# A change to a kernel

A Trainium2 kernel in raw Bass. Each change is traced through the code before it is run; then its result is given, and at the end why.

## The inputs

From the reference program:

~~~python
kernel_name = 'mk_gnn_resnorm_d1_gnn_r64_184bc8'
_drawn_inputs = setup_inputs
def setup_inputs(seed: int=0):
    np.random.seed(seed)
    _w = jnp.asarray
    def _rec_inputs():
        import jax
        import jax.numpy as jnp
        _gk = jax.random.key(seed)
        x = -0.0003713 + 1 * jax.random.normal(jax.random.fold_in(_gk, 1), (50000, 256), jnp.float32)
        src = jax.random.randint(jax.random.fold_in(_gk, 2), (25000,), 0, 50000, jnp.int32)
        dst = jnp.minimum((50000 * jax.random.uniform(jax.random.fold_in(_gk, 3), (25000,)) ** 2.0).astype(jnp.int32), 49999)
        _o = jnp.argsort(dst, stable=True)
        src = src[_o]
        dst = dst[_o]
        return (x, src, dst)
    x, src, dst = _rec_inputs()
    def _L0_gnn_setup():
        import jax, jax.numpy as jnp
        import numpy as np
        N = 50000
        E = 500000
        D = 256
        key = jax.random.key(seed)
        ks = jax.random.split(key, 12)
        s = 0.02
        x = jax.random.normal(ks[0], (N, D), dtype=jnp.float32)
        edge_index = jax.random.randint(ks[1], (2, E), 0, N, dtype=jnp.int64)
        W1 = jax.random.normal(ks[2], (D, 2 * D), dtype=jnp.float32) * s
        b1 = jax.random.normal(ks[3], (D,), dtype=jnp.float32) * s
        W2 = jax.random.normal(ks[4], (D, D), dtype=jnp.float32) * s
        b2 = jax.random.normal(ks[5], (D,), dtype=jnp.float32) * s
        w_ih = jax.random.normal(ks[6], (3 * D, D), dtype=jnp.float32) * s
        w_hh = jax.random.normal(ks[7], (3 * D, D), dtype=jnp.float32) * s
        b_ih = jax.random.normal(ks[8], (3 * D,), dtype=jnp.float32) * s
        b_hh = jax.random.normal(ks[9], (3 * D,), dtype=jnp.float32) * s
        gamma = jnp.ones((D,), dtype=jnp.float32)
        beta = jnp.zeros((D,), dtype=jnp.float32)
        return {'x': x, 'edge_index': edge_index, 'W1': W1, 'b1': b1, 'W2': W2, 'b2': b2, 'w_ih': w_ih, 'w_hh': w_hh, 'b_ih': b_ih, 'b_hh': b_hh, 'gamma': gamma, 'beta': beta}
    _L0_gnn_all = _L0_gnn_setup()
    _L0_gnn_in = {k: v for k, v in _L0_gnn_all.items() if k in ('W1', 'b1', 'W2', 'b2', 'w_ih', 'w_hh', 'b_ih', 'b_hh', 'gamma', 'beta')}
    del _L0_gnn_all
    return {'x': x, 'src': src, 'dst': dst, 'L0_gnn_W1': _L0_gnn_in['W1'], 'L0_gnn_b1': _L0_gnn_in['b1'], 'L0_gnn_W2': _L0_gnn_in['W2'], 'L0_gnn_b2': _L0_gnn_in['b2'], 'L0_gnn_w_ih': _L0_gnn_in['w_ih'], 'L0_gnn_w_hh': _L0_gnn_in['w_hh'], 'L0_gnn_b_ih': _L0_gnn_in['b_ih'], 'L0_gnn_b_hh': _L0_gnn_in['b_hh'], 'L0_gnn_gamma': _L0_gnn_in['gamma'], 'L0_gnn_beta': _L0_gnn_in['beta']}
def setup_inputs(seed=0):
    import zlib
    import numpy as np
    out = dict(_drawn_inputs(seed))
    spreads = {'L0_gnn_gamma': (1.0, 0.2), 'L0_gnn_beta': (0.0, 0.1)}
    factors = {'L0_gnn_W1': 7.12,
     'L0_gnn_b1': 8.0,
     'L0_gnn_W2': 6.92,
     'L0_gnn_b2': 8.0,
     'L0_gnn_w_ih': 6.696,
     'L0_gnn_b_ih': 5.35,
     'L0_gnn_b_hh': 8.0}
    for name, (base, spread) in spreads.items():
        noise = np.random.default_rng([zlib.crc32(name.encode()), seed]).standard_normal(out[name].shape)
        drawn = base * np.exp(spread * noise) if base else spread * noise
        out[name] = jnp.asarray(drawn.astype(out[name].dtype))
    for name, factor in factors.items():
        out[name] = (out[name] * factor).astype(out[name].dtype)
    return out
~~~

## The kernel

This version passes the check below. Parts that the changes do not touch are left out, as marked.

~~~python
from contextlib import ExitStack
import numpy as np
import concourse.bass as bass
from concourse import mybir
P = 128
D = 256
KC = D // P
G3 = 3 * D
NODES = 50000
EDGES = 25000
BLOCKS = 392
PAIRS = BLOCKS // 2
NODES_PAD = BLOCKS * P
TILES = 196
EDGES_PAD = TILES * P
QUAD = 4
SPAN = QUAD * P
LAG = 2 * QUAD
QU = 4
TURNS = PAIRS // QU
XE = 4
EU = 4
LOC = G3
HALF = G3 + 4
ROW = 2 * HALF
SLOTS = P - 2
# ... lines 27 to 29 left out
T_LOW = 8
CODE_EXP = 127 + 10 - 24
EPS_LN = 1e-5
EPS_CNT = 1e-8
C_IDENT, C_LOWER, C_UPTO, C_IOTA = 0, P, 2 * P, 3 * P
# ... lines 35 to 52 left out
def gnn_layer(nc, x, xt, src, dst, w1t, b1, w2, b2, wiht, whht, bih, bhh, gamma, beta, consts, out):
    f32, f32r, i32 = mybir.dt.float32, mybir.dt.float32r, mybir.dt.int32
# ... lines 55 to 57 left out
    with ctx:
        def sb(name, shape, dt=f32, until=ctx):
            return until.enter_context(nc.sbuf_tensor(name, shape, dt))
        def sem(name):
            return ctx.enter_context(nc.semaphore(name))
# ... lines 63 to 66 left out
        counts = nc.dram_tensor("counts", [2, BLOCKS * P], f32, kind="Internal").ap()
        cst = sb("cst", [P, C_ALL])
        ident = cst[:, C_IDENT:C_IDENT + P]
# ... lines 70 to 73 left out
        srci, dsti = sb("srci", [P, TILES], i32), sb("dsti", [P, TILES], i32)
        blkf, locf, ranks = (sb(n, [P, TILES]) for n in ("blkf", "locf", "ranks"))
        slot_row = sb("slot_row", [P, BLOCKS], i32)
        slot_used = sb("slot_used", [P, BLOCKS])
        rcount = sb("rcount", [P, BLOCKS])
        whh = sb("whh", [P, KC, G3])
        bias_hn = sb("bias_hn", [P, D], f32r)
# ... lines 81 to 86 stand in the diff
        levels = sb("levels", [1, 1], i32)
        early = ExitStack()
        before, put = sb("before", [P, ROW], f32r, until=early), sb("put", [P, ROW], f32r, until=early)
        total = sb("total", [P, 2, G3], until=early)
        bias_c, bias_gate = sb("bias_c", [P, G3], until=early), sb("bias_gate", [P, G3], until=early)
        edges_of, at_least_1 = sb("edges_of", [P, BLOCKS], until=early), sb("at_least_1", [P, BLOCKS], until=early)
        count_rows = sb("count_rows", [P, 4, 2, P], until=early)
# ... lines 94 to 104 stand in the diff
        rank = sb("rank", [P, 2], until=early)
        picked = sb("picked", [P, BLOCKS], fp16, until=early)
        setup = ExitStack()
        stage = sb("stage", [P, 2 * KC, D], until=setup)
# ... lines 109 to 129 stand in the diff
        uu, yy = sb("uu", [P, QU, 2 * D]), sb("yy", [P, QU, 2 * D])
        pn = [ctx.enter_context(nc.psum_tensor(f"banks{i}", [P, 2, 2, 512], f32)) for i in range(2)]
        pe_t, p_cum = pn[0][:, 0, 0, :], pn[0][:, 0, 1, :]
        p_tab, p_cnt = pn[0][:, 1, 0, :], pn[0][:, 1, 1, :]
        p_hid, p_g = pn[1][:, 0, :, :], pn[1][:, 1, :, :]
        ld_e, ld_c, ld_w1, ld_w = sem("ld_e"), sem("ld_c"), sem("ld_w1"), sem("ld_w")
        idx_ready, w1_hi, w1_ready = sem("idx_ready"), sem("w1_hi"), sem("w1_ready")
        b2_ready, wc_mm, wc_hi, wc_lo = sem("b2_ready"), sem("wc_mm"), sem("wc_hi"), sem("wc_lo")
        rb_mm, rb_cp, rb_step, rb_ready = sem("rb_mm"), sem("rb_cp"), sem("rb_step"), sem("rb_ready")
        cn_ready, cn_mm, cn_cp, cn_put = sem("cn_ready"), sem("cn_mm"), sem("cn_cp"), sem("cn_put")
        idx_now = sem("idx_now")
        got_src, got_dst, e_stored = sems("got_src", XE), sems("got_dst", XE), sems("e_stored", EU)
        e_xt, e_hi, e_lo = sem("e_xt"), sem("e_hi"), sem("e_lo")
        e_hid, e_sil, e_sh, e_sl = sems("e_hid", KC), sems("e_sil", KC), sems("e_sh", KC), sems("e_sl", KC)
        e_g, e_gh, e_gl, e_loc = sems("e_g", 2), sems("e_gh", 2), sems("e_gl", 2), sem("e_loc")
        e_oh, e_cum, e_rank, e_one, e_tab = (sem(n) for n in ("e_oh", "e_cum", "e_rank", "e_one", "e_tab"))
        pool_passed, dve_passed, sp_passed = sem("pool_passed"), sem("dve_passed"), sem("sp_passed")
        t_step, tab_ready, rc_step, rc_ready = sem("t_step"), sem("tab_ready"), sem("rc_step"), sem("rc_ready")
        node_const, mg_zero = sem("node_const"), sem("mg_zero")
        lv_top, lv_row, lv_ready = sem("lv_top"), sem("lv_row"), sem("lv_ready")
        v_init, v_cn = sem("v_init"), sem("v_cn")
        v_zero, v_oh, v_tab, v_step, v_rows = (sem(n) for n in ("v_zero", "v_oh", "v_tab", "v_step", "v_rows"))
# ... lines 152 to 157 left out
        S = {n: sem(n) for n in names}
        def need(eng, s, value):
            if not isinstance(value, int) or value > 0:
                eng.wait_ge(s, value)
        def need_apart(eng, passed, s, value):
            need(eng, s, value)
            eng.sem_inc(passed)
# ... lines 165 to 168 left out
        def quad(g, u):
            return g * 2 + u // QUAD
        def has_tile(g, u):
            return not isinstance(g, int) or 0 <= slot(g, u) < TILES
        def has_quad(g, u):
# ... lines 174 to 187 stand in the diff
            return q // 2 + 1 if isinstance(q, int) else (q - u) // 2 + u // 2 + 1
        def node_turns(eng, parts, first, last):
            def step(q, u):
                for part, lag in parts:
                    if not isinstance(q, int) or 0 <= q + lag < PAIRS:
                        part(q + lag, (u + lag) % QU)
            head = QU * (-(min(lag for _, lag in parts) // QU) + 1)
            tail = PAIRS - QU * -(-max(lag for _, lag in parts) // QU)
            for q in range(first, head):
                step(q, q % QU)
            with eng.Fori(head // QU, tail // QU) as g:
                for u in range(QU):
                    step(g * QU + u, u)
            for q in range(tail, PAIRS + last):
                step(q, q % QU)
        block = ctx.enter_context(nc.Block())
        W_LOADS = 12
# ... lines 205 to 210 stand in the diff
            sp.dma_start(dsti[:, :], dst.rearrange("(p t) -> p t", p=P)).then_inc(ld_e, 16)
# ... lines 212 to 228 stand in the diff
            def store_messages(g, u):
                g, u = ago(g, u, LAG)
                if has_tile(g, u):
                    t = slot(g, u)
                    sp.wait_ge(e_gl[0], t + 1)
                    sp.wait_ge(e_gl[1], t + 1)
                    sp.wait_ge(e_loc, t + 1)
# ... lines 236 to 254 stand in the diff
                        sp.dma_start(sums[h][bass.ds(q * P, P), :], put[:, :].bitcast(f32)).then_inc(v_put, 16)
                        need_apart(sp, sp_passed, v_put, q * 32 + (16 * h + 16))
                sp.wait_ge(cn_put, 32 * len(CHUNKS))
                with sp.Fori(0, n_levels) as lv:
                    with sp.Fori(0, PAIRS) as q:
                        for h in range(2):
                            n = lv * BLOCKS + q * 2 + h
                            sp.dma_start(before[:, :].bitcast(f32), sums[h][bass.ds(q * P, P), :]).then_inc(v_prev, 16)
                            need_apart(sp, sp_passed, v_add, n + 1)
                            sp.dma_start(sums[h][bass.ds(q * P, P), :], put[:, :].bitcast(f32)).then_inc(v_put, 16)
# ... lines 265 to 287 left out
        def gather(dst_tile, table, rows, done, bound=None):
# ... lines 289 to 293 left out
        def _(pool):
            last_row = pool.to_reg(EDGES_PAD - 1)
            pool.wait_ge(ld_e, 32)
            def gather_edges(t0, turn_no, side):
# ... lines 298 to 300 left out
                nc.gpsimd.tensor_copy(src_now[:, side, :], srci[:, bass.ds(t0, XE)]).then_inc(idx_now, 1)
                nc.gpsimd.tensor_copy(dst_now[:, side, :], dsti[:, bass.ds(t0, XE)]).then_inc(idx_now, 1)
                pool.wait_ge(idx_now, 2 * turn_no + 2)
                for u in range(XE):
                    need_apart(pool, pool_passed, e_xt, t0 + (u - XE + 1))
                    gather(xsrc[:, u, :], src_now[:, side, u:u + 1], x, got_src[u])
                    gather(xdst[:, u, :], dst_now[:, side, u:u + 1], x, got_dst[u])
            E_TURNS = TILES // XE
            gather_edges(0, 0, 0)
            nc.gpsimd.memset(halves[:, :], -0.5).then_inc(node_const, 1)
# ... lines 311 to 320 stand in the diff
                    nc.gpsimd.tensor_copy(rows_now[:, 2 * u:2 * u + 4], slot_row[:, bass.ds(2 * q, 4)])\
                        .then_inc(idx_now, 1)
                    pool.wait_ge(idx_now, 2 * E_TURNS + duo(q, u))
                def gather_rows(q, u):
                    if u % 2 == 0 and not summed:
                        copy_rows(q, u)
                    for h in range(2):
                        to = mg[:, u, h, :].bitcast(f32)
                        need_apart(pool, pool_passed, S[f"n_sg{h}"], q - QU + 1)
                        if summed:
                            nc.gpsimd.dma_start(to, sums[h][bass.ds(q * P, P), :])\
                                .then_inc(got_m[2 * u + h], 16)
# ... lines 333 to 339 stand in the diff
                        .then_inc(S["n_xb"], 1)
                def inv_std1(q, u):
                    if u % 2 == 1:
                        pool.wait_ge(S["n_v1"], duo(q, u))
                        need(pool, S["n_u"], q - QU + 1)
# ... lines 345 to 347 left out
                            in1=halves[:, :], op=ALU.pow).then_inc(S["n_r1"], 1)
                def inv_std2(q, u):
                    pool.wait_ge(S["n_v2"], q + 1)
# ... lines 351 to 357 stand in the diff
            with pool.If(n_levels > 1):
                with pool.Fori(0, n_levels) as lv:
                    with pool.Fori(0, BLOCKS) as b:
                        n = lv * BLOCKS + b
                        pool.wait_ge(v_rows, lv + 1)
# ... lines 363 to 367 left out
                pool.wait_ge(tab_ready, 2)
# ... lines 369 to 372 left out
        def _(act):
# ... lines 374 to 392 left out
            def edge_message_hi(g, u, part):
                t = slot(g, u)
                n0, n1 = ((0, 2 * D), (2 * D, G3))[part]
# ... lines 396 to 398 left out
            def edge_slot(g, u):
# ... lines 400 to 407 left out
            for n in range(QUAD):
                edge_slot(0, n)
            for i in range(KC):
                act.wait_ge(wc_mm, i + 1)
                for c, (n0, n1) in enumerate(((0, 2 * D), (2 * D, G3))):
                    nc.scalar.activation(wsh[:, i, n0:n1], (p_hid, p_g)[i][:, c, 0:n1 - n0], ACT.Copy).then_inc(wc_hi, 1)
# ... lines 414 to 424 stand in the diff
                nc.scalar.activation(rz[:, u % 2, h, :], pn[u % 2][:, h, 0, :], ACT.Sigmoid).then_inc(S[f"n_rz{h}"], 1)
            def gates0(q, u):
                gates(q, u, 0)
# ... lines 428 to 435 left out
            def tanh(q, u):
                act.wait_ge(S["n_npre"], q + 1)
                need(act, S["n_xn"], q - 1)
                nc.scalar.activation(nt[:, u % 2, :], npre[:, u % 2, :], ACT.Tanh).then_inc(S["n_tanh"], 1)
            def last_norm(q, u):
                act.wait_ge(S["n_nmr"], q + 1)
                need(act, n_stored[u], 16 * nth(q, u))
                for h in range(2):
                    last = nc.scalar.activation(yy[:, u, h * D:(h + 1) * D], uu[:, u, h * D:(h + 1) * D],
                                                ACT.Identity, bias=nmr[:, u, h:h + 1], scale=rs2[:, u, h:h + 1])
                last.then_inc(S["n_y"], 1)
            def squares(q, u):
                act.wait_ge(S["n_nm2"], q + 1)
                need(act, S["n_v2"], q - QU + 1)
                need(act, n_stored[u], 16 * nth(q, u))
                for h in range(2):
# ... lines 452 to 461 stand in the diff
        def _(dve):
            dve.wait_ge(ld_e, 32)
            dve.wait_ge(ld_c, 16)
# ... lines 465 to 468 left out
            nc.vector.tensor_copy(blocks[:, :], cst[:, C_BLOCK:C_BLOCK + BLOCKS]).then_inc(idx_ready, 1)
            nc.vector.tensor_scalar(iota1[:, :], cst[:, C_IOTA:C_IOTA + P], 1.0, None, ALU.add).then_inc(idx_ready, 1)
            nc.vector.tensor_scalar(pairi[:, :], srci[:, :], 8, None, ALU.arith_shift_right).then_inc(idx_ready, 1)
            nc.vector.tensor_scalar(parity[:, :], srci[:, :], 1, None, ALU.bitwise_and).then_inc(idx_ready, 1)
            nc.vector.tensor_scalar(place[:, :], srci[:, :], 1, None, ALU.arith_shift_right).then_inc(idx_ready, 1)
            nc.vector.memset(ones[:, :].bitcast(f32), 1.0).then_inc(idx_ready, 1)
            nc.vector.memset(ranks[:, :], 0.0).then_inc(idx_ready, 1)
# ... lines 476 to 480 left out
            nc.vector.scalar_tensor_tensor(out=blkf[:, :], in0=pairf[:, :], scalar=2.0, in1=parityf[:, :],
                                           op0=ALU.mult, op1=ALU.add).then_inc(idx_ready, 1)
            nc.vector.tensor_scalar(locf[:, :], loci[:, :], 1.0, None, ALU.add).then_inc(idx_ready, 1)
            dve.wait_ge(idx_ready, N_IDX)
# ... lines 485 to 494 stand in the diff
                dve.wait_ge(e_hi, t + 1)
                need(dve, e_hid[1], k - 1)
                nc.vector.tensor_tensor(el[at], pe_t.rearrange("p (c e) -> p c e", c=2 * KC), eh[at].bitcast(f32),
                                        ALU.subtract).then_inc(e_lo, 1)
            def edge_block(g, u):
                t = slot(g, u)
                need(dve, e_tab, t - 1)
# ... lines 502 to 528 left out
            def edge_message_lo(g, u, part):
                t = slot(g, u)
                n0, n1 = ((0, 2 * D), (2 * D, G3))[part]
# ... lines 532 to 537 left out
            def edge_slot(g, u):
# ... lines 539 to 545 left out
                if u % 2 == 1 and has_quad(*ago(g, u, QUAD)):
# ... lines 547 to 549 left out
                    edge_local(g, u)
                    edge_message_lo(g, u, 0)
                    edge_message_lo(g, u, 1)
# ... lines 553 to 589 stand in the diff
                nc.vector.tensor_scalar(low, code, 13, T_LOW - 1, ALU.arith_shift_right, ALU.bitwise_and)\
# ... lines 591 to 628 stand in the diff
                nc.vector.memset(put[:, :].bitcast(f32), 0.0).then_inc(v_zero, 1)
                dve.wait_ge(v_zero, 1)
                nc.vector.tensor_copy(put[:, LOC:LOC + 1], cst[:, C_PART:C_PART + 1]).then_inc(v_zero, 1)
                dve.wait_ge(v_cn, 1)
                for r in range(2):
                    for c in range(len(CHUNKS)):
                        last = nc.vector.tensor_scalar(count_rows[:, c, r, :], cst[:, C_IOTA:C_IOTA + P], float(SLOTS + r),
                                                       None, ALU.is_equal)
                    last.then_inc(v_zero, 1)
                def first_sums(b, stored):
# ... lines 639 to 646 left out
                    nc.vector.tensor_copy(put[:, 0:G3], total[:, 1, :]).then_inc(v_acc, 1)
                    dve.wait_ge(v_acc, b * 3 + 3)
                    nc.vector.tensor_tensor(put[:, HALF:HALF + G3], total[:, 1, :], put[:, 0:G3].bitcast(f32),
                                            ALU.subtract).then_inc(v_init, 1)
# ... lines 651 to 653 left out
                with dve.Fori(0, n_levels) as lv:
                    with dve.Fori(0, TILES) as t:
                        dve.wait_ge(v_tab, lv * TILES + t + 1)
                        nc.vector.tensor_scalar(ohb[:, 0, :], blocks[:, :], blkf[:, bass.ds(t, 1)], None,
                                                ALU.is_equal).then_inc(v_oh, 1)
                        nc.vector.tensor_scalar(oha[:, 0, :], slots[:, :], ranks[:, bass.ds(t, 1)],
# ... lines 660 to 666 stand in the diff
                        n = lv * BLOCKS + b
                        dve.wait_ge(v_got, n * 16 + 16)
                        nc.vector.tensor_scalar(oh[:, 0, 0, :], iota1[:, :], mg[:, 0, 0, LOC:LOC + 1].bitcast(f32),
                                                slot_used[:, bass.ds(b, 1)], ALU.is_equal, ALU.mult)\
# ... lines 671 to 676 left out
                        dve.wait_ge(v_acc, n * 3 + (3 * BLOCKS + 1))
# ... lines 678 to 686 left out
            def one_hot(q, u):
                for h in range(2):
                    need(dve, S[f"n_sg{h}"], q - QU + 1)
                    dve.wait_ge(got_m[2 * u + h], 16 * (nth(q, u) + 1))
                    last = nc.vector.tensor_scalar(oh[0:SLOTS, u, h, :], iota1[0:SLOTS, :],
# ... lines 692 to 740 left out
            def var_eps2(q, u):
# ... lines 742 to 749 left out
            def stats1(q, u):
                dve.wait_ge(S["n_xn"], q + 1)
                for h in range(2):
                    last = nc.vector.bn_stats(st1[:, u, h, :], xn[:, u, h * D:(h + 1) * D])
                last.then_inc(S["n_s1"], 1)
            def aggregate1(q, u):
                need_apart(dve, dve_passed, S["n_s1"], q + 1)
                for h in range(2):
                    last = nc.vector.bn_aggr(ag1[:, u, h, :], st1[:, u, h, :])
                last.then_inc(S["n_a1"], 1)
            def var_eps1(q, u):
                if u % 2 == 1:
# ... lines 762 to 770 stand in the diff
                return nc.tensor.matmul(out_, lhsT, rhs, start=start, stop=stop, skip_group_check=skip)
            pe.wait_ge(ld_c, 16)
            pe.wait_ge(idx_ready, N_IDX)
            def edge_transpose(g, u):
                t, nth_ = slot(g, u), quad(g, u) + 1
                pe.wait_ge(got_src[u % XE], 16 * nth_)
                pe.wait_ge(got_dst[u % XE], 16 * nth_)
                need(pe, e_lo, t)
                for c in range(2 * KC):
                    tile = (xsrc if c < KC else xdst)[:, u % XE, (c % KC) * P:(c % KC + 1) * P]
                    last = nc.tensor.transpose(pe_t[:, c * P:(c + 1) * P], tile, ident)
                last.then_inc(e_xt, 1)
# ... lines 783 to 807 left out
            def edge_project(g, u):
# ... lines 809 to 812 left out
                for part, (n0, n1) in enumerate(((0, 2 * D), (2 * D, G3))):
                    need(pe, e_gl[part], t)
                    o = p_g[:, part, 0:n1 - n0]
                    for m in range(KC):
# ... lines 817 to 819 left out
                        last = mm(o, l, wsh[:, m, n0:n1], False, m == KC - 1, True)
                    last.then_inc(e_g[part], 1)
            def edge_slot(g, u):
# ... lines 823 to 832 left out
            for n in range(QUAD):
                edge_slot(0, n)
            pe.wait_ge(ld_w, 16 * W_LOADS)
            for i in range(KC):
                for c, (n0, n1) in enumerate(((0, 2 * D), (2 * D, G3))):
                    for o in range(KC):
                        last = mm((p_hid, p_g)[i][:, c, 0:n1 - n0], w2s[:, o, i * P:(i + 1) * P], wih[:, o, n0:n1],
# ... lines 840 to 873 stand in the diff
            with pe.If(n_levels > 1):
                pe.sem_inc(v_tab)
                pe.sem_inc(v_sum)
                with pe.Fori(0, n_levels) as lv:
                    def level_tile(t, first):
                        pe.wait_ge(v_oh, (lv * TILES + t) * 2 + 2)
                        mm(p_tab[:, 0:BLOCKS], oha[:, 0, :], ohb[:, 0, :], first, True, True).then_inc(v_tab, 1)
# ... lines 881 to 883 left out
                    with pe.Fori(0, BLOCKS) as b:
                        pe.wait_ge(v_one, lv * BLOCKS + b + 1)
# ... lines 886 to 910 left out
def kernel(x, src, dst, L0_gnn_W1, L0_gnn_b1, L0_gnn_W2, L0_gnn_b2, L0_gnn_w_ih, L0_gnn_w_hh,
# ... lines 912 to 931 left out
    for name, a in ins.items():
        arrays[f"in_{name}"] = a
        args.append(nc.dram_tensor(f"in_{name}", a.shape, mybir.dt.from_np(a.dtype), kind="ExternalInput").ap())
    args.append(nc.dram_tensor("out_y", (NODES_PAD, D), mybir.dt.float32, kind="ExternalOutput").ap())
# ... lines 936 to 938 left out
~~~

## The check

Each version is built for the chip and then run in the instruction-level simulator with its race detector on. The run must end, and the outputs must be finite and agree with the reference within bounds. A version can fail by a data race, a semaphore race, a deadlock, NaN or inf, wrong values, a read of memory that it has not written, or a refusal by the build. The simulator fills memory that was never written with NaN and refuses most reads of bytes that still belong to an earlier tile.

## Change 1, to the kernel above

~~~diff
--- before.py
+++ after.py
@@ -81,6 +81,7 @@
         bias_rows = sb("bias_rows", [P, ROW], f32r)
         ones = sb("ones", [P, P], f32r)
         gammab, betab = sb("gammab", [P, D]), sb("betab", [P, 2 * D])
+        warm = sb("warm", [P, 1])
         rows_now = sb("rows_now", [P, 2 * QU], i32)
         halves = sb("halves", [P, 4])
         top, levf, levi = sb("top", [P, 1]), sb("levf", [1, 1]), sb("levi", [1, 1], i32)
@@ -94,11 +95,11 @@
         slot_bits, slot_parts = sb("slot_bits", [P, 3, BLOCKS], i32, until=early), sb("slot_parts", [P, 4, BLOCKS], until=early)
         eh, el = (sb(n, [P, 2, 2 * KC, SPAN], f32r, until=early) for n in ("eh", "el"))
         sil = sb("sil", [P, KC, SPAN], until=early)
+        w1h, w1l = (sb(n, [P, 2 * KC, D], f32r, until=early) for n in ("w1h", "w1l"))
+        xsrc, xdst = (sb(n, [P, XE, D], until=early) for n in ("xsrc", "xdst"))
         silh, sill = (sb(n, [P, 2, KC, SPAN], f32r, until=early) for n in ("silh", "sill"))
-        w1h, w1l = (sb(n, [P, 2 * KC, D], f32r, until=early) for n in ("w1h", "w1l"))
         wsh, wsl = sb("wsh", [P, KC, G3], f32r, until=early), sb("wsl", [P, KC, G3], f32r, until=early)
         b1s = sb("b1s", [P, KC], until=early)
-        xsrc, xdst = (sb(n, [P, XE, D], until=early) for n in ("xsrc", "xdst"))
         src_now, dst_now = sb("src_now", [P, 2, XE], i32, until=early), sb("dst_now", [P, 2, XE], i32, until=early)
         ohb, oha = sb("ohb", [P, 2, BLOCKS], fp16, until=early), sb("oha", [P, 2, P], fp16, until=early)
         ohl = sb("ohl", [P, 2, P], fp16, until=early)
@@ -109,21 +110,19 @@
         w2s, b2s = sb("w2s", [P, KC, D], until=setup), sb("b2s", [P, KC], until=setup)
         b2b = sb("b2b", [P, KC, P], until=setup)
         wih = sb("wih", [P, KC, G3], until=setup)
-        brow = sb("brow", [1, 6 * D], until=setup)
         parity, place, pairi, loci = (sb(n, [P, TILES], i32, until=setup) for n in ("parity", "place", "pairi", "loci"))
         pairf, parityf = sb("pairf", [P, TILES], until=setup), sb("parityf", [P, TILES], until=setup)
-        b_hi, b_lo = sb("b_hi", [P, D], f32r, until=setup), sb("b_lo", [P, D], until=setup)
-        c_hi, c_lo = sb("c_hi", [P, G3], f32r, until=setup), sb("c_lo", [P, G3], until=setup)
         setup.close()
         msg = sb("msg", [P, EU, ROW], f32r, until=early)
         early.close()
         xs, xts = sb("xs", [P, QU, 2 * D]), sb("xts", [P, QU, 2 * D])
         xb, xn = sb("xb", [P, QU, 2 * D]), sb("xn", [P, QU, 2 * D])
+        nt, diff, zd = (sb(n, [P, 2, 2 * D]) for n in ("nt", "diff", "zd"))
         mg = sb("mg", [P, QU, 2, ROW], f32r)
         oh = sb("oh", [P, QU, 2, P], f32r)
         rz = sb("rz", [P, 2, 2, 2 * D])
         rhn, npre = sb("rhn", [P, 2, 2, D]), sb("npre", [P, 2, 2 * D])
-        nt, diff, zd, tg = (sb(n, [P, 2, 2 * D]) for n in ("nt", "diff", "zd", "tg"))
+        tg = sb("tg", [P, 2, 2 * D])
         st1, ag1 = sb("st1", [P, QU, 2, 6]), sb("ag1", [P, QU, 2, 2])
         usum, nm2, sq2 = (sb(n, [P, QU, 2]) for n in ("usum", "nm2", "sq2"))
         ve1, ve2, rs1, rs2, nmr = (sb(n, [P, QU, 2]) for n in ("ve1", "ve2", "rs1", "rs2", "nmr"))
@@ -174,14 +173,18 @@
             return not isinstance(g, int) or 0 <= quad(g, u) < TILES // QUAD
         EDGE_SLOTS = TILES + LAG
         EDGE_HEAD = 12
-        def edge_slots(eng, part, first=0):
+        def edge_slots(eng, part, first=0, also=None):
             for n in range(first, EDGE_HEAD):
                 part(n // 8, n % 8)
+                if also is not None:
+                    also(n)
             with eng.Fori(1, TILES // 8 - 1) as g:
                 for v in range(8):
                     part(g + (4 + v) // 8, (4 + v) % 8)
             for n in range(TILES - 8, EDGE_SLOTS):
                 part(n // 8, n % 8)
+                if also is not None:
+                    also(n)
         def nth(q, u):
             return (q if isinstance(q, int) else q - u) // QU + (0 if isinstance(q, int) else u // QU)
         def duo(q, u):
@@ -205,6 +208,10 @@
         N_IDX = 16
         RB_STEPS = 9
         CHUNKS = ((0, P), (P, 2 * P), (2 * P, 3 * P), (3 * P, BLOCKS))
+        def store_counts(eng, c):
+            b0, b1 = CHUNKS[c]
+            eng.dma_start(counts[:, b0 * P:b1 * P].rearrange("r (b l) -> b r l", l=P),
+                          count_rows[0:b1 - b0, c, :, :]).then_inc(cn_put, 16)
         @block.sync
         def _(sp):
             sp.dma_start(srci[:, :], src.rearrange("(p t) -> p t", p=P)).then_inc(ld_e, 16)
@@ -212,17 +219,16 @@
             sp.dma_start(cst[:, :], consts).then_inc(ld_c, 16)
             sp.dma_start(stage[:, :, :], w1t.rearrange("(k p) n -> p k n", p=P)).then_inc(ld_w1, 16)
             row = "(a n) -> a n"
-            more = [(wih[:, :, :], wiht.rearrange("(k p) n -> p k n", p=P)),
-                    (w2s[:, :, :], w2.rearrange("(k p) n -> p k n", p=P)),
-                    (brow[:, 0:3 * D], bih.rearrange(row, a=1)),
-                    (brow[:, 3 * D:6 * D], bhh.rearrange(row, a=1)),
+            more = [(b2s[:, k:k + 1], b2[k * P:(k + 1) * P].rearrange("(p a) -> p a", a=1)) for k in range(KC)]
+            more += [(b1s[:, k:k + 1], b1[k * P:(k + 1) * P].rearrange("(p a) -> p a", a=1)) for k in range(KC)]
+            more += [(w2s[:, :, :], w2.rearrange("(k p) n -> p k n", p=P)),
+                    (wih[:, :, :], wiht.rearrange("(k p) n -> p k n", p=P)),
                     (whh[:, :, :], whht.rearrange("(k p) n -> p k n", p=P)),
+                    (bias_gate[:, :], bih.rearrange(row, a=1).to_broadcast([P, G3])),
+                    (total[:, 0, :], bhh.rearrange(row, a=1).to_broadcast([P, G3])),
                     (gammab[:, :], gamma.rearrange(row, a=1).to_broadcast([P, D])),
                     (betab[:, 0:D], beta.rearrange(row, a=1).to_broadcast([P, D])),
                     (betab[:, D:2 * D], beta.rearrange(row, a=1).to_broadcast([P, D]))]
-            for k in range(KC):
-                more.append((b2s[:, k:k + 1], b2[k * P:(k + 1) * P].rearrange("(p a) -> p a", a=1)))
-                more.append((b1s[:, k:k + 1], b1[k * P:(k + 1) * P].rearrange("(p a) -> p a", a=1)))
             for a, b in more:
                 sp.dma_start(a, b).then_inc(ld_w, 16)
             assert len(more) == W_LOADS
@@ -236,19 +242,14 @@
                     sp.dma_start(messages[bass.ds(t * P, P), :], msg[:, u % EU, :].bitcast(f32))\
                         .then_inc(e_stored[u % EU], 16)
             edge_slots(sp, store_messages)
-            def store_counts():
-                for c, (b0, b1) in enumerate(CHUNKS):
-                    sp.dma_start(counts[:, b0 * P:b1 * P].rearrange("r (b l) -> b r l", l=P),
-                                 count_rows[0:b1 - b0, c, :, :]).then_inc(cn_put, 16)
-            sp.wait_ge(cn_cp, 2)
-            store_counts()
             sp.wait_ge(lv_ready, 1)
             n_levels = sp.value_load(levels[0:1, 0:1], min_val=1, max_val=MAX_LEVELS)
             with sp.If(n_levels > 1):
                 sp.wait_ge(cn_put, 16 * len(CHUNKS))
                 sp.sem_inc(v_cn)
                 sp.wait_ge(v_zero, 4)
-                store_counts()
+                for c in range(len(CHUNKS)):
+                    store_counts(sp, c)
                 with sp.Fori(0, PAIRS) as q:
                     for h in range(2):
                         sp.wait_ge(v_init, q * 2 + (h + 1))
@@ -311,10 +312,17 @@
             with pool.Fori(0, E_TURNS // 2) as g:
                 for side in range(2):
                     gather_edges((g * 2 + (side + 1)) * XE, g * 2 + (side + 1), (side + 1) % 2)
+            pool.wait_ge(rb_ready, 2)
+            for m in range(KC):
+                pool.wait_ge(e_hid[m], TILES // QUAD)
+                pool.wait_ge(e_sl[m], TILES // QUAD)
+            for u in range(QU // 2, QU):
+                for h in range(2):
+                    nc.gpsimd.tensor_copy(mg[:, u, h, :], bias_rows[:, :].bitcast(f32)).then_inc(mg_zero, 1)
+            pool.wait_ge(tab_ready, 1)
+            pool.wait_ge(mg_zero, 2 * QU)
             for u in range(EU):
                 pool.wait_ge(e_stored[u], 16 * (TILES // EU))
-            pool.wait_ge(tab_ready, 1)
-            pool.wait_ge(mg_zero, 2 * QU)
             def node_stage(summed):
                 def copy_rows(q, u):
                     need(pool, S["n_oh"], q - QU + 2)
@@ -333,7 +341,7 @@
                         else:
                             gather(to, rows_now[:, 2 * u + h:2 * u + h + 1], messages, got_m[2 * u + h], last_row)
                 def add_beta(q, u):
-                    pool.wait_ge(S["n_rz1"], min(q + 2, PAIRS) if isinstance(q, int) else q + 2)
+                    pool.wait_ge(S["n_a1"], min(q + 2, PAIRS) if isinstance(q, int) else q + 2)
                     need(pool, S["n_u"], q - QU + 1)
                     pool.wait_ge(got_x[u], 16 * (nth(q, u) + 1))
                     nc.gpsimd.tensor_tensor(out=xb[:, u, :], in0=xs[:, u, :], in1=betab[:, :], op=ALU.add)\
@@ -351,7 +359,7 @@
                     need(pool, S["n_y"], q - QU + 1)
                     nc.gpsimd.tensor_tensor(out=rs2[:, u, :], in0=ve2[:, u, :], in1=halves[:, 0:2], op=ALU.pow)\
                         .then_inc(S["n_r2"], 1)
-                node_turns(pool, ((add_beta, -2), (gather_rows, 4), (inv_std1, -2), (inv_std2, -5)), first=-4, last=5)
+                node_turns(pool, ((gather_rows, 4), (inv_std1, -2), (inv_std2, -5), (add_beta, -2)), first=-4, last=5)
             pool.wait_ge(ld_w, 16 * W_LOADS)
             pool.wait_ge(lv_ready, 1)
             n_levels = pool.value_load(levels[0:1, 0:1], min_val=1, max_val=MAX_LEVELS)
@@ -414,11 +422,27 @@
             act.wait_ge(rb_mm, 1)
             nc.scalar.activation(bias_c[:, 0:2 * D], p_hid[:, 0, :], ACT.Copy).then_inc(rb_cp, 1)
             nc.scalar.activation(bias_c[:, 2 * D:G3], p_hid[:, 1, 0:D], ACT.Copy).then_inc(rb_cp, 1)
-            nc.scalar.activation(bias_gate[:, 0:2 * D], p_g[:, 0, :], ACT.Copy).then_inc(rb_cp, 1)
-            nc.scalar.activation(bias_gate[:, 2 * D:G3], p_g[:, 1, 0:D], ACT.Copy).then_inc(rb_cp, 1)
-            nc.scalar.activation(b_hi[:, :], p_g[:, 1, D:2 * D], ACT.Copy).then_inc(rb_cp, 1)
-            act.wait_ge(rb_ready, 1)
-            edge_slots(act, edge_slot, first=QUAD)
+            def tail(n):
+                if n == TILES + 4:
+                    act.wait_ge(rb_ready, 2)
+                    for m in range(KC):
+                        act.wait_ge(e_hid[m], TILES // QUAD)
+                        act.wait_ge(e_sl[m], TILES // QUAD)
+                if n >= TILES + 4:
+                    k = n - TILES - 4
+                    nc.scalar.activation(mg[:, k // 2, k % 2, :], bias_rows[:, :].bitcast(f32), ACT.Copy).then_inc(mg_zero, 1)
+                if n == TILES + 5:
+                    for r, bank in enumerate((p_cnt, p_tab)):
+                        act.wait_ge(cn_mm, r + 1)
+                        nc.scalar.activation(count_rows[:, :, r, :], bank.rearrange("p (c l) -> p c l", l=P), ACT.Copy)\
+                            .then_inc(cn_cp, 1)
+                if n == TILES + 6:
+                    act.wait_ge(cn_cp, 2)
+                    for c in range(len(CHUNKS)):
+                        store_counts(act, c)
+            edge_slots(act, edge_slot, first=QUAD, also=tail)
+            act.wait_ge(ld_c, 16)
+            nc.scalar.activation(warm[:, :], ident[:, 0:1], ACT.Sigmoid)
             def gates(q, u, h):
                 act.wait_ge(S[f"n_g{h}"], q + 1)
                 need(act, S["n_zd"], q - 1)
@@ -452,10 +476,6 @@
                     last = nc.scalar.activation(yy[:, u, h * D:(h + 1) * D], uu[:, u, h * D:(h + 1) * D], ACT.Square,
                                                 bias=nm2[:, u, h:h + 1], accum_out=sq2[:, u, h:h + 1])
                 last.then_inc(S["n_sq2"], 1)
-            for r in range(2):
-                act.wait_ge(cn_mm, r + 1)
-                nc.scalar.activation(count_rows[:, :, r, :], p_hid[:, r, :].rearrange("p (c l) -> p c l", l=P), ACT.Copy)\
-                    .then_inc(cn_cp, 1)
             act.wait_ge(rc_ready, 1)
             node_turns(act, ((last_norm, -6), (tanh, -1), (gates0, 0), (mean_scale, 1), (squares, -4), (gates1, 0)), first=-1, last=7)
         @block.vector
@@ -485,10 +505,6 @@
             dve.wait_ge(w1_hi, 1)
             nc.vector.tensor_tensor(w1l[:, :, :], stage[:, :, :], w1h[:, :, :].bitcast(f32), ALU.subtract)\
                 .then_inc(w1_ready, 1)
-            dve.wait_ge(ld_w, 16 * W_LOADS)
-            for k in range(KC):
-                nc.vector.tensor_scalar(b2b[:, k, :], ones[:, :].bitcast(f32), b2s[:, k:k + 1], None, ALU.mult)\
-                    .then_inc(b2_ready, 1)
             def edge_lo(g, u):
                 t, k = slot(g, u), quad(g, u)
                 at = (slice(None), u // QUAD, slice(None), slice(u % QUAD * P, (u % QUAD + 1) * P))
@@ -553,37 +569,19 @@
             edge_block(0, 0)
             for n in range(QUAD):
                 edge_slot(0, n)
+            dve.wait_ge(ld_w, 16 * W_LOADS)
+            for k in range(KC):
+                nc.vector.tensor_scalar(b2b[:, k, :], ones[:, :].bitcast(f32), b2s[:, k:k + 1], None, ALU.mult)\
+                    .then_inc(b2_ready, 1)
             for i in range(KC):
                 for c, (n0, n1) in enumerate(((0, 2 * D), (2 * D, G3))):
                     dve.wait_ge(wc_hi, 2 * i + c + 1)
                     nc.vector.tensor_tensor(wsl[:, i, n0:n1], (p_hid, p_g)[i][:, c, 0:n1 - n0],
                                             wsh[:, i, n0:n1].bitcast(f32), ALU.subtract).then_inc(wc_lo, 1)
-            dve.wait_ge(rb_cp, 5)
-            nc.vector.memset(bias_rows[:, :].bitcast(f32), 0.0).then_inc(rb_step, 1)
-            nc.vector.tensor_tensor(b_lo[:, :], p_g[:, 1, D:2 * D], b_hi[:, :].bitcast(f32), ALU.subtract).then_inc(rb_step, 1)
-            nc.vector.tensor_scalar(c_lo[:, :], bias_c[:, :], ident[:, SLOTS:SLOTS + 1], None, ALU.mult).then_inc(rb_step, 1)
-            dve.wait_ge(rb_step, 3)
-            nc.vector.tensor_scalar(b_lo[:, :], b_lo[:, :], ident[:, 1:2], None, ALU.mult).then_inc(rb_step, 1)
-            nc.vector.scalar_tensor_tensor(out=c_lo[:, :], in0=bias_gate[:, :], scalar=ident[:, P - 1:P], in1=c_lo[:, :],
-                                           op0=ALU.mult, op1=ALU.add).then_inc(rb_step, 1)
-            dve.wait_ge(rb_step, 5)
-            nc.vector.scalar_tensor_tensor(out=bias_hn[:, :], in0=b_hi[:, :].bitcast(f32), scalar=ident[:, 0:1],
-                                           in1=b_lo[:, :], op0=ALU.mult, op1=ALU.add).then_inc(rb_step, 1)
-            nc.vector.tensor_copy(c_hi[:, :], c_lo[:, :]).then_inc(rb_step, 1)
-            dve.wait_ge(rb_step, 7)
-            nc.vector.tensor_copy(bias_rows[:, 0:G3], c_hi[:, :].bitcast(f32)).then_inc(rb_step, 1)
-            nc.vector.tensor_tensor(bias_rows[:, HALF:HALF + G3], c_lo[:, :], c_hi[:, :].bitcast(f32), ALU.subtract)\
-                .then_inc(rb_step, 1)
-            dve.wait_ge(rb_step, RB_STEPS)
-            nc.vector.memset(b_lo[:, :], 0.0).then_inc(rb_ready, 1)
-            nc.vector.memset(msg[:, :, LOC:HALF].bitcast(f32), 0.0).then_inc(node_const, 1)
-            nc.vector.memset(msg[:, :, HALF + G3:ROW].bitcast(f32), 0.0).then_inc(node_const, 1)
-            dve.wait_ge(node_const, 3)
-            edge_slots(dve, edge_slot, first=QUAD)
-            def make_table(step, n, done):
-                code = p_tab[:, 0:BLOCKS].bitcast(i32)
-                high, low, place_ = (slot_bits[:, k, :] for k in range(3))
-                empty, first, row, summed = (slot_parts[:, k, :] for k in range(4))
+            code = p_tab[:, 0:BLOCKS].bitcast(i32)
+            high, low, place_ = (slot_bits[:, k, :] for k in range(3))
+            empty, first_row, row, summed = (slot_parts[:, k, :] for k in range(4))
+            def table_fields(step):
                 nc.vector.tensor_scalar(slot_used[:, :], p_tab[:, 0:BLOCKS], 0.0, None, ALU.is_gt).then_inc(step, 1)
                 nc.vector.tensor_scalar(empty, p_tab[:, 0:BLOCKS], 0.0, EMPTY, ALU.is_equal, ALU.mult).then_inc(step, 1)
                 nc.vector.tensor_scalar(high, code, 23, None, ALU.arith_shift_right).then_inc(step, 1)
@@ -591,38 +589,78 @@
                     .then_inc(step, 1)
                 nc.vector.tensor_scalar(place_, code, 16, P - 1, ALU.arith_shift_right, ALU.bitwise_and)\
                     .then_inc(step, 1)
+            def table_rows(step, n, done):
                 dve.wait_ge(step, n + 5)
-                nc.vector.tensor_scalar(first, high, float(-CODE_EXP), float(T_LOW * P), ALU.add, ALU.mult)\
+                nc.vector.tensor_scalar(first_row, high, float(-CODE_EXP), float(T_LOW * P), ALU.add, ALU.mult)\
                     .then_inc(step, 1)
                 nc.vector.scalar_tensor_tensor(out=row, in0=low, scalar=float(P), in1=place_,
                                                op0=ALU.mult, op1=ALU.add).then_inc(step, 1)
                 dve.wait_ge(step, n + 7)
-                nc.vector.tensor_tensor(summed, first, row, ALU.add).then_inc(step, 1)
+                nc.vector.tensor_tensor(summed, first_row, row, ALU.add).then_inc(step, 1)
                 dve.wait_ge(step, n + 8)
                 nc.vector.tensor_tensor(slot_row[:, :], summed, empty, ALU.add).then_inc(done, 1)
             TABLE_STEPS = 8
-            dve.wait_ge(e_one, 3 * TILES)
-            nc.vector.reduce_max(top[:, :], ranks[:, :], axis=mybir.AxisListType.X).then_inc(lv_top, 1)
-            dve.wait_ge(e_tab, TILES)
-            make_table(t_step, 0, tab_ready)
-            nc.vector.tensor_copy(edges_of[:, :], p_cnt[:, 0:BLOCKS]).then_inc(cn_ready, 1)
-            nc.vector.tensor_scalar(at_least_1[:, :], p_cnt[:, 0:BLOCKS], 1.0, None, ALU.max).then_inc(cn_ready, 1)
-            dve.wait_ge(cn_ready, 2)
-            nc.vector.tensor_scalar(rcount[:, :], at_least_1[:, :], EPS_CNT, None, ALU.add).then_inc(rc_step, 1)
-            dve.wait_ge(lv_row, 1)
-            nc.vector.reduce_max(levf[:, :], p_cum[0:1, 0:P], axis=mybir.AxisListType.X).then_inc(lv_top, 1)
-            dve.wait_ge(lv_top, 2)
-            nc.vector.tensor_scalar(levi[:, :], levf[:, :], 521.0, 65536.0, ALU.mult, ALU.add).then_inc(lv_top, 1)
-            dve.wait_ge(lv_top, 3)
-            nc.vector.tensor_scalar(levels[:, :], levi[:, :], 16, None, ALU.arith_shift_right).then_inc(lv_ready, 1)
-            dve.wait_ge(rc_step, 1)
-            nc.vector.reciprocal(rcount[:, :], rcount[:, :]).then_inc(rc_ready, 1)
-            dve.wait_ge(e_g[1], TILES)
-            for u in range(EU):
-                dve.wait_ge(e_stored[u], 16 * (TILES // EU))
-            for u in range(QU):
-                for h in range(2):
-                    nc.vector.tensor_copy(mg[:, u, h, :], bias_rows[:, :].bitcast(f32)).then_inc(mg_zero, 1)
+            hn_all, c_lo, c_hi = total[:, 0, 2 * D:G3], total[:, 1, :], put[:, 0:G3]
+            b_hi, b_lo = before[:, 0:D], before[:, D:2 * D].bitcast(f32)
+            def bias_step(n):
+                if n == QUAD:
+                    nc.vector.memset(bias_rows[:, :].bitcast(f32), 0.0).then_inc(rb_step, 1)
+                    nc.vector.tensor_copy(b_hi, hn_all).then_inc(rb_step, 1)
+                if n == QUAD + 1:
+                    dve.wait_ge(rb_mm, 1)
+                    nc.vector.memset(msg[:, :, LOC:HALF].bitcast(f32), 0.0).then_inc(node_const, 1)
+                    nc.vector.memset(msg[:, :, HALF + G3:ROW].bitcast(f32), 0.0).then_inc(node_const, 1)
+                    nc.vector.tensor_tensor(bias_gate[:, 0:2 * D], bias_gate[:, 0:2 * D], total[:, 0, 0:2 * D], ALU.add)\
+                        .then_inc(rb_step, 1)
+                    dve.wait_ge(rb_step, 2)
+                    nc.vector.tensor_tensor(b_lo, hn_all, b_hi.bitcast(f32), ALU.subtract).then_inc(rb_step, 1)
+                if n == QUAD + 2:
+                    dve.wait_ge(rb_cp, 2)
+                    nc.vector.tensor_scalar(c_lo, bias_c[:, :], ident[:, SLOTS:SLOTS + 1], None, ALU.mult).then_inc(rb_step, 1)
+                    dve.wait_ge(rb_step, 4)
+                    nc.vector.tensor_scalar(b_lo, b_lo, ident[:, 1:2], None, ALU.mult).then_inc(rb_step, 1)
+                if n == QUAD + 3:
+                    dve.wait_ge(node_const, 3)
+                    dve.wait_ge(rb_step, 6)
+                    nc.vector.scalar_tensor_tensor(out=c_lo, in0=bias_gate[:, :], scalar=ident[:, P - 1:P], in1=c_lo,
+                                                   op0=ALU.mult, op1=ALU.add).then_inc(rb_step, 1)
+                    nc.vector.scalar_tensor_tensor(out=bias_hn[:, :], in0=b_hi.bitcast(f32), scalar=ident[:, 0:1],
+                                                   in1=b_lo, op0=ALU.mult, op1=ALU.add).then_inc(rb_ready, 1)
+                if n == QUAD + 4:
+                    dve.wait_ge(rb_step, 7)
+                    nc.vector.tensor_copy(c_hi, c_lo).then_inc(rb_step, 1)
+                if n == QUAD + 5:
+                    dve.wait_ge(rb_step, 8)
+                    nc.vector.tensor_copy(bias_rows[:, 0:G3], c_hi.bitcast(f32)).then_inc(rb_step, 1)
+                if n == QUAD + 6:
+                    dve.wait_ge(rb_step, 9)
+                    nc.vector.tensor_tensor(bias_rows[:, HALF:HALF + G3], c_lo, c_hi.bitcast(f32), ALU.subtract)\
+                        .then_inc(rb_ready, 1)
+            def tail(n):
+                bias_step(n)
+                if n == TILES + 1:
+                    dve.wait_ge(e_one, 3 * TILES)
+                    nc.vector.reduce_max(top[:, :], ranks[:, :], axis=mybir.AxisListType.X).then_inc(lv_top, 1)
+                    dve.wait_ge(e_tab, TILES)
+                    nc.vector.tensor_copy(edges_of[:, :], p_cnt[:, 0:BLOCKS]).then_inc(cn_ready, 1)
+                    nc.vector.tensor_scalar(at_least_1[:, :], p_cnt[:, 0:BLOCKS], 1.0, None, ALU.max).then_inc(cn_ready, 1)
+                if n == TILES + 2:
+                    table_fields(t_step)
+                if n == TILES + 3:
+                    table_rows(t_step, 0, tab_ready)
+                if n == TILES + 4:
+                    dve.wait_ge(cn_ready, 2)
+                    nc.vector.tensor_scalar(rcount[:, :], at_least_1[:, :], EPS_CNT, None, ALU.add).then_inc(rc_step, 1)
+                    dve.wait_ge(lv_row, 1)
+                    nc.vector.reduce_max(levf[:, :], p_cum[0:1, 0:P], axis=mybir.AxisListType.X).then_inc(lv_top, 1)
+                    dve.wait_ge(lv_top, 2)
+                    nc.vector.tensor_scalar(levi[:, :], levf[:, :], 521.0, 65536.0, ALU.mult, ALU.add).then_inc(lv_top, 1)
+                    dve.wait_ge(lv_top, 3)
+                    nc.vector.tensor_scalar(levels[:, :], levi[:, :], 16, None, ALU.arith_shift_right).then_inc(lv_ready, 1)
+                if n == TILES + 5:
+                    dve.wait_ge(rc_step, 1)
+                    nc.vector.reciprocal(rcount[:, :], rcount[:, :]).then_inc(rc_ready, 1)
+            edge_slots(dve, edge_slot, first=QUAD, also=tail)
             dve.wait_ge(lv_ready, 1)
             n_levels = dve.value_load(levels[0:1, 0:1], min_val=1, max_val=MAX_LEVELS)
             with dve.If(n_levels > 1):
@@ -660,7 +698,8 @@
                                                 cst[:, bass.ds(C_CODE + t, 1)], ALU.is_equal, ALU.mult)\
                             .then_inc(v_oh, 1)
                     dve.wait_ge(v_tab, lv * TILES + TILES + 1)
-                    make_table(v_step, lv * (TABLE_STEPS + 1), v_rows)
+                    table_fields(v_step)
+                    table_rows(v_step, lv * (TABLE_STEPS + 1), v_rows)
                     nc.vector.tensor_scalar(ranks[:, :], ranks[:, :], float(-SLOTS), None, ALU.add).then_inc(v_step, 1)
                     need_apart(dve, dve_passed, v_step, (lv + 1) * (TABLE_STEPS + 1))
                     with dve.Fori(0, BLOCKS) as b:
@@ -762,9 +801,9 @@
                     dve.wait_ge(S["n_a1"], q + 1)
                     nc.vector.tensor_scalar(ve1[:, u - 1:u + 1, :], ag1[:, u - 1:u + 1, :, 1], EPS_LN, None, ALU.add)\
                         .then_inc(S["n_v1"], 1)
-            node_turns(dve, ((gated_h, -1), (n_input, -1), (var_eps2, -5), (residual, -4), (one_hot, 3), (minus_mean, -4),
+            node_turns(dve, ((gated_h, -1), (n_input, -1), (var_eps2, -5), (residual, -4), (one_hot, 2), (minus_mean, -4),
                              (subtract_n, -1), (z_diff, -1), (x_new, -1), (scale_gamma, -3), (stats1, -1), (shift, -5),
-                             (aggregate1, -1), (var_eps1, -1)), first=-3, last=5)
+                             (aggregate1, -1), (var_eps1, -1)), first=-2, last=5)
         @block.tensor
         def _(pe):
             def mm(out_, lhsT, rhs, start, stop, skip=False):
@@ -840,34 +879,36 @@
                                   o == 0, o == KC - 1)
                 last.then_inc(wc_mm, 1)
             pe.wait_ge(b2_ready, KC)
-            one = ones[0:1, :].bitcast(f32)
-            pe.wait_ge(wc_lo, 4)
+            pe.wait_ge(wc_lo, 2)
             for c, (n0, n1) in enumerate(((0, 2 * D), (2 * D, G3))):
                 for o in range(KC):
-                    mm(p_hid[:, c, 0:n1 - n0], b2b[:, o, :], wih[:, o, n0:n1], o == 0, o == KC - 1)
-            mm(p_g[:, 0, :], one, brow[:, 0:2 * D], True, False)
-            mm(p_g[:, 0, :], one, brow[:, 3 * D:5 * D], False, True)
-            mm(p_g[:, 1, 0:D], one, brow[:, 2 * D:3 * D], True, True)
-            mm(p_g[:, 1, D:2 * D], one, brow[:, 5 * D:6 * D], True, True).then_inc(rb_mm, 1)
+                    last = mm(p_hid[:, c, 0:n1 - n0], b2b[:, o, :], wih[:, o, n0:n1], o == 0, o == KC - 1)
+            last.then_inc(rb_mm, 1)
             pe.wait_ge(w1_ready, 1)
-            pe.wait_ge(rb_ready, 1)
-            edge_slots(pe, edge_slot, first=QUAD)
+            pe.wait_ge(rb_cp, 2)
+            pe.wait_ge(wc_lo, 4)
+            def tail(n):
+                if n == TILES + 3:
+                    pe.wait_ge(lv_top, 1)
+                    mm(p_cum[0:1, 0:P], top[:, :], ident, True, True).then_inc(lv_row, 1)
+                if n == TILES + 4:
+                    pe.wait_ge(cn_ready, 2)
+                    pe.wait_ge(tab_ready, 1)
+                    for of, bank in ((edges_of, p_cnt), (at_least_1, p_tab)):
+                        for c, (b0, b1) in enumerate(CHUNKS):
+                            last = nc.tensor.transpose(bank[0:b1 - b0, c * P:(c + 1) * P], of[:, b0:b1], ident)
+                        last.then_inc(cn_mm, 1)
+            edge_slots(pe, edge_slot, first=QUAD, also=tail)
+            pe.wait_ge(rb_ready, 2)
             def segment_products(h, set_, one_hots, rows):
                 for part, (n0, n1) in enumerate(((0, 2 * D), (2 * D, G3))):
                     o = set_[:, h, part, 0:n1 - n0]
                     mm(o, one_hots, rows[:, n0:n1], True, False, True)
                     last = mm(o, one_hots, rows[:, HALF + n0:HALF + n1], False, True, True)
                 return last
-            pe.wait_ge(cn_ready, 2)
-            pe.wait_ge(e_sh[1], TILES // QUAD)
-            for r, of in enumerate((edges_of, at_least_1)):
-                for c, (b0, b1) in enumerate(CHUNKS):
-                    last = nc.tensor.transpose(p_hid[0:b1 - b0, r, c * P:(c + 1) * P], of[:, b0:b1], ident)
-                last.then_inc(cn_mm, 1)
-            pe.wait_ge(lv_top, 1)
-            mm(p_cum[0:1, 0:P], top[:, :], ident, True, True).then_inc(lv_row, 1)
             pe.wait_ge(lv_ready, 1)
             pe.wait_ge(rc_ready, 1)
+            pe.wait_ge(cn_cp, 2)
             for part in range(2):
                 pe.wait_ge(e_gl[part], TILES)
             n_levels = pe.value_load(levels[0:1, 0:1], min_val=1, max_val=MAX_LEVELS)
~~~

### Trace

1. Hunks in order.
- `warm` [P,1] is added. Early buffers are reordered (`w1h`/`w1l`, `xsrc`/`xdst` ahead of `silh`). `brow`, `b_hi`, `b_lo`, `c_hi`, `c_lo` leave the setup area. `nt, diff, zd` move ahead of `mg`.
- `edge_slots` gains `also(n)` in head and tail. `store_counts` becomes a function per chunk.
- SP load list reordered: `bih` goes to `bias_gate`, `bhh` to `total[:, 0, :]`. SP's first count store is dropped.
- Pool fills `mg[2..3]`, ACT fills `mg[0..1]` (`mg_zero`). `add_beta` waits on `n_a1`.
- ACT's tail copies counts from `p_cnt`, `p_tab` and issues their stores. DVE does the bias in `bias_step` (`rb_step`, `rb_ready`) and table, levels and `rcount` in `tail`.
- `one_hot` lag becomes 2. PE drops the bias-row matmuls; count transposes go to `p_cnt` and `p_tab` instead of `p_hid`.

2. Load list: 2+2 bias columns, `w2s`, `wih`, `whh`, `bias_gate`, `total`, `gammab`, two `betab` halves make 12 = `W_LOADS`. DVE waits `ld_w` 192 before `b2b` and before `bias_step`, so `total` and `bias_gate` are loaded before use.

3. Does the early `mg` fill hit live buffers? Bytes from the early base: `before` 0, `put` 6176, `total` 12352, `bias_c` 18496, `bias_gate` 21568, `edges_of` 24640, `at_least_1` 26208, `count_rows` 27776, `slot_bits` 31872, `slot_parts` 36576, `eh` 42848, `el` 59232, `sil` 75616, `w1h` 79712, `w1l` 83808, `xsrc` 87904, `xdst` 92000 to 96096. Node side: `xs, xts, xb, xn` end at 32768, `nt, diff, zd` at 45056, `mg` spans 45056 to 94464. So `mg` covers only `eh` through part of `xdst`. `e_hid[m]` 49 follows PE's reads of eh, el and w1, with the transposes of `xsrc`/`xdst` earlier on PE; `e_sl[m]` 49 follows the reads of `sil`. Both writers wait for these values. `count_rows` and `slot_parts` lie below `mg`. Closed by those waits, as far as the printed lines show.

4. Bias chain. `rb_step`: memset 1, `b_hi` 2, gate sum 3, `b_lo` 4, `c_lo` 5, scaled `b_lo` 6, `c_lo` 7, `c_hi` 8, `bias_rows` 9. The waits 2, 4, 6, 7, 8, 9 each cover the producer, all increments being from one in-order engine. `rb_ready` reaches 2 with the last half of `bias_rows`; all three readers wait for 2.

5. `msg` over the setup area: its memsets at n=5 wait `rb_mm` 1, which follows PE's last reads of `wih`, `b2b` and `w2s`; `stage` was consumed before `w1_ready`, on DVE, and PE waited for DVE's later `b2_ready` before `rb_mm`. DVE then waits `node_const` 3 at n=7, before tile 0 reaches `LAG` = 8. Closed.

6. PSUM in setup: PE waits `wc_lo` 2 before overwriting `p_hid` (i=0 uses both its banks), then `wc_lo` 4 before later `p_g` use and `rb_cp` 2 before hidden products overwrite `p_hid`. Closed.

7. Can the tail lock? DVE n=197 raises `lv_top` 1 and `cn_ready` 2; n=199 raises `tab_ready`. PE n=199 needs `lv_top` 1, n=200 needs `cn_ready` 2 and `tab_ready` 1. DVE n=200 needs `lv_row` from PE n=199. ACT n=201 needs `cn_mm` 2 from PE n=200. The printed edges point backwards in slots. The lags behind `e_one` and `e_tab` are in lines left out.

8. Do PE's transposes overwrite banks still being read? `cn_ready` 2 follows both reads of `p_cnt`; `tab_ready` follows `table_fields` on `p_tab` through the `step` waits. Ordered.

9. What does ACT read out of those banks? The copy is `nc.scalar.activation(count_rows[:, :, r, :], bank.rearrange("p (c l) -> p c l", l=P), ACT.Copy)`: all 128 partitions and all 512 columns. PE writes `bank[0:b1 - b0, c * P:(c + 1) * P]`. Chunks 0 to 2 are 128 blocks wide: columns 0 to 383 on all partitions. Chunk 3 is (384, 392): 8 partitions, columns 384 to 511. So on partitions 8 to 127, columns 384 to 511 hold whatever came earlier.

10. Did anything earlier write columns 392 to 511 of those banks? `p_tab, p_cnt = pn[0][:, 1, 0, :], pn[0][:, 1, 1, :]`. The printed table product writes `p_tab[:, 0:BLOCKS]` with the moving operand `ohb[:, 0, :]` of 392 columns, and ahead of the node stage DVE reads both banks only as `0:BLOCKS`. Setup products go to `p_hid` and `p_g`, which are `pn[1]`. Edge transposes use `pe_t`, the level row `p_cum`: two other banks of `pn[0]`. Thus columns 392 to 511 on partitions 8 to 127, 120 by 120 words in each bank, have no printed writer. The edge-loop lines that fill the two banks are left out, but their one-hot operand is also `BLOCKS` wide.

11. Did the old form have this hole? It transposed into `p_hid[..., r, ...]`, whose two banks had been filled across 512 columns by hidden products of `SPAN` = 512 columns on all partitions. The same partial chunk 3 there left old finite numbers. The move of bank is what exposes unwritten words.

12. Does the garbage matter? `store_counts` sends `count_rows[0:8, 3]` for chunk 3, so the bad words never reach DRAM; `count_rows` is only staging. But the ACT instruction itself reads never-written PSUM, which the simulator holds as NaN, and the check forbids such a read. The Trainium skill says a matmul's `first_mm` clears written bits, not data, so the transposes do not define the rest of the bank.

13. Remaining places. `cn_put`: 64 from ACT's four stores, SP waits 64 before `v_cn` and adds 64 more; the total 128 matches `32 * len(CHUNKS)`. `add_beta(q-2)` waits `n_a1` ≥ q, met by DVE turn q, and `gather_rows` is ahead of it on Pool. `copy_rows` in turn q wants `n_oh` ≥ q+2, given by `one_hot(q+1)` in DVE turn q−1. `warm` is only written. No fault found there.

14. Weighing: the uncovered read at ACT slot n = 201 happens on every schedule and is ahead of the node stage. The main doubt is whether an unseen line fills the whole banks, or whether the event shows as NaN on the way rather than as an unwritten read. The forecast is a refused read of PSUM words that nothing wrote, in the count copy from `p_cnt`.

Verdict before the run: it reads memory that it has not written, or goes out of bounds (chance of passing: 24 in 100).

### Result

The version read memory that it had not written, or went out of bounds.

~~~text
RuntimeError: Attempt to read data for psum tensor banks0 (id: 1) accessed memory that's partially uninitialized
~~~

## Trying a fix

Steps 9 and 10 found this fault. `banks0` is `pn[0]`, which holds `p_cnt` and `p_tab`; ACT's count copy reads 512 columns on every partition, past the 8 rows of chunk 3. The copy must stop at `b1 - b0` rows, exactly what `store_counts` sends.

~~~diff
--- before.py
+++ after.py
@@ -435,6 +435,8 @@
                     for r, bank in enumerate((p_cnt, p_tab)):
                         act.wait_ge(cn_mm, r + 1)
-                        nc.scalar.activation(count_rows[:, :, r, :], bank.rearrange("p (c l) -> p c l", l=P), ACT.Copy)\
-                            .then_inc(cn_cp, 1)
+                        for c, (b0, b1) in enumerate(CHUNKS):
+                            last = nc.scalar.activation(count_rows[0:b1 - b0, c, r, :], bank[0:b1 - b0, c * P:(c + 1) * P],
+                                                        ACT.Copy)
+                        last.then_inc(cn_cp, 1)
                 if n == TILES + 6:
                     act.wait_ge(cn_cp, 2)
~~~

Each copy now reads exactly the rows and columns that PE transposed before `cn_mm`, and the four stores read exactly those rows of `count_rows`. `cn_cp` still ends at 2, since only the last of each four copies increments it, on an in-order engine. No buffer grows. The remaining risk is a fault that the refused read hid: an early buffer under the node tiles, or a node-stage wait against a left-out line. Chance of passing: 79 in 100.

The patched version passed the check.

The pass confirms that the over-wide count copy was the refused read and that no further fault shows in the simulator; the patched version was not run on a chip. The patch cures the fault: ACT now reads only what PE transposed, with no order added. It gives up the copy of a whole bank in one instruction, so two copies become eight.

## Why change 1 failed

The deciding rule, no read of unwritten memory, comes from the check. Before the change, the copy read `p_hid`, in `pn[1]`, whose two banks earlier products had likely filled; part of those lines is left out. The same partial last chunk therefore met old finite numbers. On a chip (not run) the code shows no harm: `store_counts` sends only `count_rows[0:b1 - b0, c, :, :]`.

The trace in hindsight. The forecast was right, by the right cause. Steps 9 and 10 decided it, and the 120 by 120 words per bank recount correctly. Step 11's "hidden products of `SPAN` = 512 columns on all partitions" rests on left-out lines: the printed setup products fill only 256 columns of the second `p_hid` bank. Step 10's account of the edge products in `p_cnt` and `p_tab` rests on the operand width for the same reason. The result settles the doubt of step 14, whether an unseen line fills the banks and whether the event shows as an unwritten read. The pass of the patched version supports steps 3 to 7 in the simulator only.

To carry over. When a result is moved to another PSUM bank, compare the partitions and columns that the reader takes with those that writers of the new bank fill, a partial last chunk above all; earlier data in the old bank may have covered the gap.
